# A change to a kernel

A Trainium2 kernel in raw Bass. Each change is traced through the code before it is run; then its result is given, and at the end why.

## The inputs

The reference program's inputs, by name, type and shape:

~~~text
x: float32 [3125, 256]
src: int32 [50000]
dst: int32 [50000]
edge_type_8: int32 [50000]
L0_gnn_W1: float32 [8, 256, 256]
L0_gnn_Wroot1: float32 [256, 256]
L0_gnn_b1: float32 [256]
L0_gnn_W2: float32 [8, 256, 256]
L0_gnn_Wroot2: float32 [256, 256]
L0_gnn_b2: float32 [256]
L1_gnn_W: float32 [256, 64]
L1_gnn_Wl: float32 [4, 64]
L1_gnn_Wr: float32 [4, 64]
L1_gnn_b: float32 [64]
~~~

## The kernel

This version passes the check below. Parts that the changes do not touch are left out, as marked.

~~~python
from contextlib import ExitStack
import numpy as np
import concourse.bass as bass
from concourse import mybir
F32 = mybir.dt.float32
F16 = mybir.dt.float16
I32 = mybir.dt.int32
U8 = mybir.dt.uint8
ALU = mybir.AluOpType
ACT = mybir.ActivationFunctionType
PE = mybir.EngineType.PE
DVE = mybir.EngineType.DVE
P = 128
SHIFT = 7
def build_gnn(nc, x, src, dst, etype, W1, Wroot1, b1, W2, Wroot2, b2, Wg, Wl, Wr, bg, out):
    N, D = x.shape
    E = src.shape[0]
    R = W1.shape[0]
    OD, HEADS = Wg.shape[1], Wl.shape[0]
    TILES = -(-N // P)
    TAIL = N - (TILES - 1) * P
    KH = D // P
    EP = next(p for p in range(P, 0, -1) if E % p == 0)
    EC = E // EP
    CHUNKS = -(-(E // P + TILES) // 16) * 16
    GROUPS = CHUNKS // 4
    TURNS = GROUPS // 4
    PLAIN_TURNS = 2
# ... lines 29 to 31 left out
    YC = R * D // 512
    BESIDE = {PLAIN_TURNS: ("hist", 2, 0), PLAIN_TURNS + 1: ("hist", 3, 2 * 5 * YC),
              PLAIN_TURNS + 2: ("perm", 3, 0)}
    PERM_BESIDE = 3 * 5 * YC
    assert PLAIN_TURNS + 3 == TILES // 5 and 5 * 5 * YC == EC // 4 and PERM_BESIDE % 4 == 0
    HC = TILES * R
    TW = OD + HEADS
    AW = D + HEADS
    EPS_LN, EPS_ROW, SLOPE = 1e-5, 1e-12, 0.2
    y_dram = nc.dram_tensor("y_rows", (TILES * P * R, D), F32, kind="Internal").ap()
    tab_dram = nc.dram_tensor("attention_rows", (TILES * P, TW), F32, kind="Internal").ap()
    y_tiles = y_dram.rearrange("(t p r) d -> p t (r d)", p=P, r=R)
    tab_tiles = tab_dram.rearrange("(t p) c -> p t c", p=P)
    with ExitStack() as ctx:
        def sb(name, shape, dt):
            return ctx.enter_context(nc.sbuf_tensor(name, shape, dt))
        def sem(name):
            return ctx.enter_context(nc.semaphore(name))
        bank = [ctx.enter_context(nc.psum_tensor(f"bank{i}", [P, 512], F32)) for i in range(6)]
        turn16 = [ctx.enter_context(nc.psum_tensor(f"turn16_{i}", [P, 1024], F16)) for i in range(2)]
        root_ps, turn_ps, count_ps, hist_ps = bank[2:6]
        perm_ps = [t[:, :].bitcast(F32) for t in turn16]
        iota16 = sb("iota16", [P, 512], F16)
        iota4 = sb("iota4", [P, P, 4], F16)
        lane_no = sb("lane_no", [P, 1], F32)
        ident = sb("ident", [P, P], F32)
        ident16 = sb("ident16", [P, P], F16)
        before = sb("before", [P, P], F32)
        ones = sb("ones", [P, P], F32)
        zeros16 = sb("zeros16", [P, CHUNKS], F16)
        eps_col = sb("eps_col", [P, 1], F32)
        bias1 = sb("bias1", [P, D], F32)
        bias2 = sb("bias2", [P, D], F32)
        biasg = sb("biasg", [P, OD], F32)
        xb = sb("xb", [P, TILES * D], F32)
        acc = sb("acc", [P, TILES * AW], F32)
        feed = sb("feed", [P, 5, D], F32)
        hT = sb("hT", [P, 5, D], F32)
        w_sb = sb("w_sb", [P, KH, R * D], F32)
        wroot_sb = sb("wroot_sb", [P, KH, D], F32)
        stats = sb("stats", [P, TILES, 6], F32)
        mv = sb("mv", [P, TILES, 2], F32)
        rstd = sb("rstd", [P, TILES], F32)
        rcnt = sb("rcnt", [P, HC], F32)
        wg_sb = sb("wg_sb", [P, KH, OD], F32)
        head_w = sb("head_w", [OD, OD + 2 * HEADS], F32)
        x1T = sb("x1T", [OD, 5, P], F32)
        tabst = sb("tabst", [P, TILES, TW], F32)
        el_tab = sb("el_tab", [P, TILES * HEADS], F32)
# ... lines 81 to 85 left out
        tile_f, pos, tile_rel = (lists[:, k, :] for k in range(3, 6))
        run = lists[:, 6:8, :]
# ... lines 88 to 91 left out
        cend = sb("cend", [P, TILES], F32)
        start = sb("start", [P, TILES], F32)
        tid_f = sb("tid_f", [1, CHUNKS], F32)
# ... lines 95 to 129 left out
        zbuf = sb("zbuf", [P, 4, 4, HEADS], F32)
        trash = sb("trash", [P, 4, R], F32)
        expo = rows[:, :, :].rearrange("p s d -> p (s d)")
        x_in, e_in, b_in = sem("x_in"), sem("e_in"), sem("b_in")
        w1_in, w2_in, wg_in = sem("w1_in"), sem("w2_in"), sem("wg_in")
        pool_const, const_done = sem("pool_const"), sem("const_done")
        dve_link = sem("dve_link")
        stats_done, sqrt_done = sem("stats_done"), sem("sqrt_done")
        normed = sem("normed")
        fed, turned, hT_done = sem("fed"), sem("turned"), sem("hT_done")
# ... lines 140 to 150 left out
        idx_placed, pool_passed = sem("idx_placed"), sem("pool_passed")
# ... lines 152 to 156 left out
        x1_prod, x1_out, tab_prod, tab_out = sem("x1_prod"), sem("x1_out"), sem("tab_prod"), sem("tab_out")
# ... lines 158 to 163 left out
        def at_least(eng, s, value):
            if not (isinstance(value, int) and value <= 0):
                eng.wait_ge(s, value)
        def turns(eng, step, lag, count=GROUPS, ring=4, peel=0):
            first = peel or (2 if lag >= 2 else 1)
            for i in range(first):
                for q in range(ring):
                    step(i, q)
            with eng.Fori(first, count // ring) as i:
                for q in range(ring):
                    step(i, q)
            for q in range(lag):
                step(count // ring, q)
        def item(i, q, lag, count=GROUPS, ring=4):
            i2, q2 = i + (q - lag) // ring, (q - lag) % ring
            there = not isinstance(i, int) or 0 <= ring * i2 + q2 < count
            return there, ring * i2 + q2, i2, q2
        def tile_ids(engine, o, g):
# ... lines 182 to 184 left out
            return ids
        def node_tile(t, width=D):
            return bass.ds(t * width, width)
        def block_numbers(q, n, blocks, first):
            at = first + (q * YC + n) * blocks
            return range(at, at + blocks)
        block = ctx.enter_context(nc.Block())
        @block.sync
        def _(sp):
            sp.dma_start(dst_i[:, :], dst.rearrange("(p c) -> p c", p=EP)).then_inc(e_in, 16)
            sp.dma_start(src_i[:, :], src.rearrange("(p c) -> p c", p=EP)).then_inc(e_in, 16)
            sp.dma_start(et_i[:, :], etype.rearrange("(p c) -> p c", p=EP)).then_inc(e_in, 16)
            sp.wait_ge(const_done, 1)
            sp.dma_start(xb[:, 0:(TILES - 1) * D].rearrange("p (t d) -> p t d", d=D),
                         x[0:(TILES - 1) * P, :].rearrange("(t p) d -> p t d", p=P)).then_inc(x_in, 16)
            sp.dma_start(xb[0:TAIL, (TILES - 1) * D:], x[(TILES - 1) * P:, :]).then_inc(x_in, 16)
            def load_weights(W, Wroot, done):
                for k in range(KH):
                    sp.dma_start(w_sb[:, k, :].rearrange("p (r e) -> p r e", r=R),
                                 W[:, k * P:(k + 1) * P, :].rearrange("r p e -> p r e")).then_inc(done, 16)
                sp.dma_start(wroot_sb[:, :, :], Wroot.rearrange("(k p) e -> p k e", p=P)).then_inc(done, 16)
            load_weights(W1, Wroot1, w1_in)
            sp.dma_start(bias1[:, :], b1.unsqueeze(0).broadcast_to([P, D])).then_inc(b_in, 16)
            sp.dma_start(bias2[:, :], b2.unsqueeze(0).broadcast_to([P, D])).then_inc(b_in, 16)
            sp.dma_start(biasg[:, :], bg.unsqueeze(0).broadcast_to([P, OD])).then_inc(b_in, 16)
            sp.dma_start(wg_sb[:, :, :], Wg.rearrange("(k p) e -> p k e", p=P)).then_inc(wg_in, 16)
            with nc.allow_non_contiguous_dma(reason="two 64 x 4 matrices, turned"):
                sp.dma_start(head_w[:, OD:OD + HEADS], Wr.rearrange("h o -> o h")).then_inc(wg_in, 16)
                sp.dma_start(head_w[:, OD + HEADS:], Wl.rearrange("h o -> o h")).then_inc(wg_in, 16)
            def store_y(layer):
                with sp.Fori(0, TILES) as t:
                    for n in range(YC):
                        sp.wait_ge(y_out, (t + layer * TILES) * YC + n + 1)
                        sp.dma_start(y_tiles[:, bass.ds(t, 1), n * 512:(n + 1) * 512],
                                     ystage[:, n:n + 1, :]).then_inc(y_stored[n], 16)
            store_y(0)
            sp.wait_ge(root_prod, TILES)
            load_weights(W2, Wroot2, w2_in)
            sp.wait_ge(added1, CHUNKS)
            store_y(1)
            for n in range(5):
                sp.wait_ge(tab_out, (n + 1) * TILES // 5)
                part = slice(n * TILES // 5, (n + 1) * TILES // 5)
                sp.dma_start(tab_tiles[:, part, :], tabst[:, part, :]).then_inc(tab_stored, 16)
            for t in range(0, TILES, 5):
                sp.wait_ge(out_done, t // 5 + 1)
                last = t + 5 >= TILES
                full = TILES - 1 - t if last else 5
                sp.dma_start(out[t * P:(t + full) * P, :].rearrange("(t p) d -> p t d", p=P),
                             xb[:, t * D:(t + full) * D].rearrange("p (t d) -> p t d", d=D)).then_inc(out_stored, 16)
                if last:
                    sp.dma_start(out[(TILES - 1) * P:, :], xb[0:TAIL, (TILES - 1) * D:]).then_inc(out_stored, 16)
            sp.wait_ge(out_stored, 16 * (-(-TILES // 5) + 1))
        @block.gpsimd
        def _(pool):
            pool.iota(iota16[:, :], [[1, 512]], base=0, channel_multiplier=0,
                      allow_small_or_imprecise_dtypes=True).then_inc(pool_const, 1)
            pool.iota(iota4[:, :, :], [[1, P], [0, 4]], base=0, channel_multiplier=0,
                      allow_small_or_imprecise_dtypes=True).then_inc(pool_const, 1)
            pool.iota(lane_no[:, :], [[1, 1]], base=0, channel_multiplier=1,
                      allow_small_or_imprecise_dtypes=True).then_inc(pool_const, 1)
            def feed_tiles(phase):
                def step(i, q):
                    t = 5 * i + q
                    if phase != 1:
                        pool.wait_ge(normed, t + 1 + phase // 2 * TILES)
                    at_least(pool, turned, t - 4 + phase * TILES)
                    pool.tensor_copy(feed[:, q, :], acc[:, node_tile(t)]).then_inc(fed, 1)
                turns(pool, step, 0, TILES, 5)
            def gather(layer, o, table, ring, used):
                def place(q, g):
                    pool.tensor_copy(idx_ring[:, 4 * q:4 * q + 4], o.idx[:, bass.ds(4 * g, 4)]).then_inc(idx_placed, 1)
                def step(i, q):
                    g = 8 * i + q
                    at_least(pool, used, g - 3)
                    pool.wait_ge(idx_placed, g + 1 + layer * (GROUPS + 1))
                    pool.sem_inc(pool_passed, 1)
                    for u in range(4):
                        if u == 2:
                            place((q + 1) % 8, g + 1)
                        s = 4 * (q % 4) + u
                        pool.indirect_dma_start(
                            out=ring[:, s, :], out_offset=None, in_=table,
                            in_offset=bass.IndirectOffsetOnAxis(ap=idx_ring[:, 4 * q + u:4 * q + u + 1], axis=0),
                        ).then_inc(landed[s], 16)
                place(0, 0)
                turns(pool, step, 0, GROUPS, 8)
            feed_tiles(0)
            pool.wait_ge(order_done, 1)
            for n in range(YC):
                pool.wait_ge(y_stored[n], 16 * TILES)
            gather(0, by_dst, y_dram, rows, summed1)
            pool.wait_ge(added1, CHUNKS)
            feed_tiles(1)
            for n in range(YC):
                pool.wait_ge(y_stored[n], 32 * TILES)
            gather(1, by_dst, y_dram, rows, summed2)
            feed_tiles(2)
            pool.wait_ge(order_done, 2)
            pool.wait_ge(tab_stored, 80)
            gather(2, by_src, tab_dram, arows, rhs_done)
            for n in range(5):
                pool.wait_ge(plus_done, n + 1)
                xs = xb[:, 5 * n * D:5 * (n + 1) * D]
                pool.tensor_tensor(xs, xs, expo[:, (n % 2) * 5 * D:(n % 2 + 1) * 5 * D], ALU.add).then_inc(out_done, 1)
        @block.tensor
        def _(pe):
            def turn_tile(i, q, phase):
                there, t, _, tq = item(i, q, 0, TILES, 5)
                if there:
                    pe.wait_ge(fed, t + 1 + phase * TILES)
                    at_least(pe, hT_done, t + phase * TILES)
                    for k in range(KH):
                        last = pe.transpose(turn_ps[:, k * P:(k + 1) * P], feed[:, tq, k * P:(k + 1) * P], ident[:, :])
                    last.then_inc(turned, 1)
            def product_tile(i, q, layer, beside=None):
                there, t, _, tq = item(i, q, 1, TILES, 5)
                if there:
                    pe.wait_ge(hT_done, t + 1 + layer * TILES)
                    for n in range(YC):
                        at_least(pe, y_out, (t + layer * TILES) * YC + n - 1)
                        for k in range(KH):
                            last = pe.matmul(bank[n % 2][:, :], hT[:, tq, k * P:(k + 1) * P],
                                             w_sb[:, k, n * 512:(n + 1) * 512], start=(k == 0), stop=(k == KH - 1))
                        last.then_inc(y_prod, 1)
                        if beside:
                            beside(n)
                    at_least(pe, root_out, t + layer * TILES)
                    for k in range(KH):
                        last = pe.matmul(root_ps[:, 0:D], hT[:, tq, k * P:(k + 1) * P], wroot_sb[:, k, :],
                                         start=(k == 0), stop=(k == KH - 1))
                    last.then_inc(root_prod, 1)
# ... lines 317 to 331 left out
            def open_sum(ps, width):
                pe.matmul(ps[:, 0:width], zeros16[:, 0:P], zeros16[:, 0:width], start=True, stop=False,
                          skip_group_check=True)
            def sum_counts(n):
                pe.wait_ge(counts_ready, n + 1)
                at_least(pe, counts_read, n)
                pe.matmul(count_ps[:, 0:TILES], ones[0:EP, :], n_in[:, :], start=True, stop=True)
                pe.matmul(count_ps[:, TILES:2 * TILES], before[0:EP, :], n_in[:, :],
                          start=True, stop=True).then_inc(counts_summed, 1)
            pe.wait_ge(const_done, 1)
            sum_counts(0)
            pe.wait_ge(w1_in, 16 * (KH + 1))
            def layer1(i, q):
                turn_tile(i, q, 0)
                product_tile(i, q, 0)
            for q in range(5):
                layer1(0, q)
            with pe.Fori(1, PLAIN_TURNS) as i:
                for q in range(5):
                    layer1(i, q)
            for i, (kind, blocks, first) in BESIDE.items():
                if first == 0:
                    if kind == "hist":
                        open_sum(hist_ps, HC)
                    else:
                        open_sum(perm_ps[0], CHUNKS)
                        open_sum(perm_ps[1], CHUNKS)
                def beside(q, n):
                    for c4 in block_numbers(q, n, blocks, first):
                        (histogram if kind == "hist" else permute)(c4, c4 % 4)
# ... lines 362 to 405 left out
            def layer2(i, q):
                turn_tile(i, q, 1)
                product_tile(i, q, 1)
# ... lines 409 to 417 left out
            def step2(i, q):
                there, g, gi, gq = item(i, q, 1)
                if there:
                    sum_rows(g, gi, gq, 1, hot2, added2, summed2)
                    permute(g + GROUPS, gq)
            turns(pe, step2, 1)
            pe.wait_ge(wg_in, 48)
            def table_rows(i, q):
                turn_tile(i, q, 2)
                there, t, _, tq = item(i, q, 1, TILES, 5)
                if there:
                    pe.wait_ge(hT_done, t + 1 + 2 * TILES)
                    at_least(pe, x1_out, t)
                    for k in range(KH):
                        last = pe.matmul(bank[0][0:OD, 0:P], wg_sb[:, k, :], hT[:, tq, k * P:(k + 1) * P],
                                         start=(k == 0), stop=(k == KH - 1))
                    last.then_inc(x1_prod, 1)
                there, t, _, tq = item(i, q, 2, TILES, 5)
                if there:
                    pe.wait_ge(x1_out, t + 1)
                    at_least(pe, tab_out, t)
                    pe.matmul(bank[1][:, 0:TW + HEADS], x1T[:, tq, :], head_w[:, :],
                              start=True, stop=True).then_inc(tab_prod, 1)
            turns(pe, table_rows, 2, TILES, 5)
            pe.wait_ge(tab_out, TILES)
            pe.wait_ge(order_done, 2)
            def step3(i, q):
                there, g, gi, gq = item(i, q, 4)
                if there:
                    pe.wait_ge(rhs_done, g + 1)
                    pe.wait_ge(hot3_w, g + 1)
                    for u in range(4):
                        s = 4 * gq + u
                        at_least(pe, added3, 4 * (g - 1) + u + 1)
                        last = pe.matmul(bank[u][:, 0:AW], hot[:, s, :], arhs[:, s, :], start=True, stop=True)
                        last.then_inc(summed3, 1)
                there, g, _, gq = item(i, q, 1)
                if there:
                    look_up(g, gq, tile_ids(PE, by_src, g), el_tab, HEADS, hotT3, z_done, looked3)
                there, g, _, gq = item(i, q, 0)
                if there:
                    turn_hot(g, gq, hot3, hotT3, turnT3)
            turns(pe, step3, 4)
        @block.scalar
        def _(act):
            def square_roots(n):
                act.wait_ge(stats_done, n + 1)
                act.activation(rstd[:, :], mv[:, :, 1], ACT.Sqrt, bias=eps_col[:, 0:1]).then_inc(sqrt_done, 1)
            def turned_out(i, q, phase):
                there, t, _, tq = item(i, q, 0, TILES, 5)
                if there:
                    act.wait_ge(turned, t + 1 + phase * TILES)
                    if phase < 2:
                        at_least(act, root_prod, t - 4 + phase * TILES)
                    else:
                        at_least(act, x1_prod, t - 4)
                    act.activation(hT[:, tq, :], turn_ps[:, 0:D], ACT.Relu).then_inc(hT_done, 1)
            def pieces_out(i, q, layer, beside=None):
                there, t, _, tq = item(i, q, 1, TILES, 5)
                if there:
                    for n in range(YC):
                        act.wait_ge(y_prod, (t + layer * TILES) * YC + n + 1)
                        at_least(act, y_stored[n], 16 * (t + layer * TILES))
                        act.activation(ystage[:, n, :], bank[n % 2][:, :], ACT.Copy).then_inc(y_out, 1)
                        if beside:
                            beside(n)
                    act.wait_ge(root_prod, t + 1 + layer * TILES)
                    act.activation(acc[:, node_tile(t)], root_ps[:, 0:D], ACT.Copy).then_inc(root_out, 1)
            def high_lanes(g, b, o, before_):
                act.wait_ge(perm_lane, g + before_ + 1)
                for u in range(4):
                    last = act.activation(lanes_hi[:, b, :, u], lanes[:, b, :, u], ACT.Copy,
                                          scale=o.hi[:, bass.ds(4 * g + u, 1)])
                last.then_inc(perm_hi, 1)
            act.wait_ge(const_done, 1)
            square_roots(0)
            def layer1(i, q):
                turned_out(i, q, 0)
                pieces_out(i, q, 0)
            for q in range(5):
                layer1(0, q)
            with act.Fori(1, PLAIN_TURNS + 2) as i:
                for q in range(5):
                    layer1(i, q)
            _, blocks, first = BESIDE[PLAIN_TURNS + 2]
            def beside(q, n):
                for c4 in block_numbers(q, n, blocks, first):
                    high_lanes(c4, c4 % 4, by_dst, 0)
# ... lines 506 to 512 left out
            def hot_turned(g, gq, turned_, used):
                act.wait_ge(turned_, g + 1)
                at_least(act, used, g - 1)
                return act.activation(hotT[:, gq % 2, :], turn16[gq % 2][:, 0:512], ACT.Copy)
# ... lines 517 to 529 left out
            def layer2(i, q):
                turned_out(i, q, 1)
                pieces_out(i, q, 1)
            turns(act, layer2, 1, TILES, 5)
            turns(act, lambda i, q: high_lanes(4 * i + q, q, by_src, GROUPS), 0)
            square_roots(1)
            def table_rows(i, q):
                turned_out(i, q, 2)
                there, t, _, tq = item(i, q, 1, TILES, 5)
                if there:
                    act.wait_ge(x1_prod, t + 1)
                    at_least(act, tab_prod, t - 4)
                    act.activation(x1T[:, tq, :], bank[0][0:OD, 0:P], ACT.Copy).then_inc(x1_out, 1)
            turns(act, table_rows, 1, TILES, 5, 2)
            def step3(i, q):
                there, g, _, gq = item(i, q, 2)
                if there:
                    act.wait_ge(z_done, g + 1)
                    at_least(act, summed3, 4 * (g - 3))
                    act.activation(arhs[:, 4 * gq:4 * gq + 4, D:AW], zbuf[:, gq, :, :], ACT.Exp).then_inc(e_done, 1)
                    act.activation(hot[:, 4 * gq:4 * gq + 4, :], hot16[:, 4 * gq:4 * gq + 4, :],
                                   ACT.Copy).then_inc(hot3_w, 1)
                there, g, _, gq = item(i, q, 0)
                if there:
                    hot_turned(g, gq, turnT3, looked3).then_inc(hotT3, 1)
            turns(act, step3, 2)
            for n in range(5):
# ... lines 557 to 563 left out
                act.wait_ge(below, 2 * n + 2)
                act.activation(e5, e5, ACT.Copy, bias=-1.0).then_inc(exp_done, 1)
        @block.vector
        def _(dve):
            linked = [0]
            def link(ins):
                linked[0] += 1
                ins.then_inc(dve_link, 1)
                dve.wait_ge(dve_link, linked[0])
            def norm_tiles(n):
                with dve.Fori(0, TILES) as t:
                    dve.bn_stats(stats[:, bass.ds(t, 1), :].rearrange("p a b -> p (a b)"), xb[:, node_tile(t)])
                link(dve.drain())
                for t in range(TILES):
                    dve.bn_aggr(mv[:, t, :], stats[:, t, :])
                link(dve.drain())
                dve.nop().then_inc(stats_done, 1)
                dve.wait_ge(sqrt_done, n + 1)
                link(dve.reciprocal(rstd[:, :], rstd[:, :]))
                with dve.Fori(0, TILES) as t:
                    dve.tensor_scalar(acc[:, node_tile(t)], xb[:, node_tile(t)],
                                      mv[:, bass.ds(t, 1), 0:1].rearrange("p a b -> p (a b)"),
                                      rstd[:, bass.ds(t, 1)], ALU.subtract, ALU.mult).then_inc(normed, 1)
            real = slice(0, EC)
            def conv_row():
                link(dve.scalar_tensor_tensor(out=tmp_i[:, real], in0=src_i[:, :], scalar=float(R), in1=et_i[:, :],
                                              op0=ALU.mult, op1=ALU.add))
                return tmp_i[:, real]
            def count(n, o, key, payload):
                link(dve.tensor_scalar(tmp_i[:, real], key, SHIFT, None, ALU.arith_shift_right))
                link(dve.tensor_copy(tile_f[:, real], tmp_i[:, real]))
                at_least(dve, counts_summed, n)
                for k in range(TILES):
                    dve.tensor_scalar(o.member[:, k, :], tile_f[:, :], float(k), None, ALU.is_equal, ALU.add,
                                      accum_out=n_in[:, k:k + 1])
                link(dve.drain())
                dve.nop().then_inc(counts_ready, 1)
                link(dve.tensor_scalar(low_i[:, real], key, P - 1, None, ALU.bitwise_and))
                if n == 0:
                    link(dve.tensor_copy(low16[:, real], low_i[:, real]))
                    link(dve.scalar_tensor_tensor(out=tile_rel[:, real], in0=tile_f[:, real], scalar=float(R),
                                                  in1=et_i[:, :], op0=ALU.mult, op1=ALU.add))
                row = payload()
                link(dve.tensor_scalar(tmp2_i[:, real], row, 4, None, ALU.arith_shift_right))
                link(dve.tensor_copy(o.hi[:, real], tmp2_i[:, real]))
                link(dve.tensor_scalar(tmp2_i[:, real], row, 15, None, ALU.bitwise_and))
                link(dve.scalar_tensor_tensor(out=pos[:, real], in0=tmp2_i[:, real], scalar=float(P),
                                              in1=low_i[:, real], op0=ALU.mult, op1=ALU.add))
                link(dve.tensor_scalar(o.lo[:, real], pos[:, real], 1.0, None, ALU.add))
            def place(n, o):
                dve.wait_ge(counts_summed, n + 1)
                link(dve.tensor_scalar(tot_i[:, :], count_ps[:, 0:TILES], float(P - 1), None, ALU.add))
                link(dve.tensor_scalar(tot_i[:, :], tot_i[:, :], SHIFT, None, ALU.arith_shift_right))
                link(dve.tensor_copy(nch[:, :], tot_i[:, :]))
                link(dve.tensor_tensor_scan(cend[:, :], nch[:, :], zeros16[:, 0:TILES], 0.0, ALU.add, ALU.add))
                link(dve.tensor_tensor(start[:, :], cend[:, :], nch[:, :], ALU.subtract))
                link(dve.scalar_tensor_tensor(out=start[:, :], in0=start[:, :], scalar=float(P),
                                              in1=count_ps[:, TILES:2 * TILES], op0=ALU.mult, op1=ALU.add))
                dve.nop().then_inc(counts_read, 1)
                link(dve.tensor_scalar(start[:, :], start[:, :], -1.0, None, ALU.add))
                link(dve.memset(pos[:, :], -1.0))
                link(dve.memset(tid_f[:, :], 0.0))
                for k in range(TILES):
                    link(dve.tensor_tensor_scan(run[:, k % 2, :], o.member[:, k, :], zeros16[0:EP, :],
                                                start[0:EP, k:k + 1], ALU.add, ALU.add))
                    link(dve.copy_predicated(pos[:, :], o.member[:, k, :], run[:, k % 2, :]))
                    link(dve.scalar_tensor_tensor(out=tid_f[:, :], in0=iota16[0:1, 0:CHUNKS], scalar=cend[0:1, k:k + 1],
                                                  in1=tid_f[:, :], op0=ALU.is_ge, op1=ALU.add))
                link(dve.tensor_scalar(o.tid[:, :], tid_f[:, :], float(TILES - 1), None, ALU.min))
                link(dve.tensor_copy(tmp_i[:, :], pos[:, :]))
                link(dve.tensor_scalar(tmp2_i[:, :], tmp_i[:, :], SHIFT, None, ALU.arith_shift_right))
                link(dve.tensor_copy(o.chunk[:, :], tmp2_i[:, :]))
                link(dve.tensor_scalar(tmp2_i[:, :], tmp_i[:, :], P - 1, None, ALU.bitwise_and))
                link(dve.tensor_copy(o.lane[:, :], tmp2_i[:, :]))
            def four(columns, g):
                return columns[:, bass.ds(4 * g, 4)].unsqueeze(1).broadcast_to([EP, P, 4])
            def columns(g, b, o, before_):
                at_least(dve, perm_used, g + before_ - 3)
                dve.tensor_tensor(lanes[:, b, :, :], iota4[0:EP, :, :], four(o.lane, g),
                                  ALU.is_equal).then_inc(perm_lane, 1)
                for u in range(4):
                    dve.tensor_scalar(wide[:, 4 * b + u, :], iota16[0:EP, 0:CHUNKS], o.chunk[:, bass.ds(4 * g + u, 1)],
                                      None, ALU.is_equal)
                dve.wait_ge(perm_lane, g + before_ + 1)
                dve.tensor_tensor(lanes_lo[:, b, :, :], lanes[:, b, :, :], four(o.lo, g),
                                  ALU.mult).then_inc(perm_ready, 1)
            def finish_order(o, n):
                dve.wait_ge(perm_used, GROUPS * (n + 1))
                hi, lo = perm_ps[0][:, 0:CHUNKS], perm_ps[1][:, 0:CHUNKS]
                link(dve.tensor_scalar(slot_i[:, :], lo, -1.0, 0.0, ALU.add, ALU.max))
                link(dve.tensor_scalar(slot2_i[:, :], slot_i[:, :], SHIFT, None, ALU.arith_shift_right))
                link(dve.scalar_tensor_tensor(out=o.idx[:, 0:CHUNKS], in0=hi, scalar=16.0, in1=slot2_i[:, :],
                                              op0=ALU.mult, op1=ALU.add))
                link(dve.tensor_scalar(empty[:, :], lo, 0.0, None, ALU.is_equal))
                link(dve.tensor_scalar(slot2_i[:, :], slot_i[:, :], P - 1, None, ALU.bitwise_and))
                link(dve.scalar_tensor_tensor(out=o.loc[:, :], in0=empty[:, :], scalar=-float(P), in1=slot2_i[:, :],
                                              op0=ALU.mult, op1=ALU.add))
                if n == 0:
                    link(dve.tensor_scalar(slot2_i[:, :], o.idx[:, 0:CHUNKS], R - 1, None, ALU.bitwise_and))
                    link(dve.tensor_copy(et_f[:, :], slot2_i[:, :]))
                dve.nop().then_inc(order_done, 1)
# ... lines 665 to 676 left out
            link(dve.tensor_scalar(before[:, :], iota16[:, 0:P], lane_no[:, 0:1], None, ALU.is_gt))
            link(dve.tensor_scalar(head_w[:, 0:OD], iota16[0:OD, 0:OD], lane_no[0:OD, 0:1], None, ALU.is_equal))
            dve.nop().then_inc(const_done, 1)
            dve.wait_ge(e_in, 48)
            count(0, by_dst, dst_i[:, :], conv_row)
            dve.wait_ge(x_in, 32)
            norm_tiles(0)
            place(0, by_dst)
            dve.wait_ge(b_in, 48)
            def hist_block(i, b):
                g = 4 * i + b
                at_least(dve, hist_used, g - 3)
                dve.tensor_tensor(lanes[:, b, :, :], iota4[0:EP, :, :], four(low16, g), ALU.is_equal)
                for u in range(4):
                    last = dve.tensor_scalar(wide[:, 4 * b + u, 0:HC], iota16[0:EP, 0:HC],
                                             tile_rel[:, bass.ds(4 * g + u, 1)], None, ALU.is_equal)
                last.then_inc(hist_ready, 1)
# ... lines 694 to 706 left out
            def add_sum(g, u, ids, source, added, target, width):
                at_least(dve, added, 4 * g + u)
                to = target[:, node_tile(ids[u], width)]
                dve.tensor_tensor(to, source, to, ALU.add).then_inc(added, 1)
            def conv_sum(gq, u):
                return bank[2 * (gq % 2) + u // 2][:, (u % 2) * D:(u % 2 + 1) * D]
# ... lines 713 to 737 left out
            dve.wait_ge(added1, CHUNKS)
            count(1, by_src, src_i[:, :], lambda: dst_i[:, :])
            place(1, by_src)
            with dve.Fori(0, TILES) as t:
                dve.tensor_tensor(xb[:, node_tile(t)], xb[:, node_tile(t)], bias2[:, :], ALU.add)
            link(dve.drain())
            def root2(i, q):
                t = 5 * i + q
                dve.wait_ge(root_out, t + 1 + TILES)
                dve.tensor_tensor(xb[:, node_tile(t)], acc[:, node_tile(t)], xb[:, node_tile(t)], ALU.add)
            turns(dve, root2, 0, TILES, 5)
            link(dve.drain())
            def step2(i, q):
                here, g, _, gq = item(i, q, 0)
                there2, g2, _, gq2 = item(i, q, 2)
                if there2:
                    ids = tile_ids(DVE, by_dst, g2)
                if here:
                    at_least(dve, summed2, g - 3)
                if there2:
                    dve.wait_ge(summed2, g2 + 1)
                for u in range(4):
                    if here:
                        last = dve.tensor_scalar(hot[:, 4 * gq + u, :], iota16[:, 0:P],
                                                 by_dst.loc[:, bass.ds(4 * g + u, 1)],
                                                 weight[:, bass.ds(4 * g + u, 1)], ALU.is_equal, ALU.mult)
                        if u == 3:
                            last.then_inc(hot2, 1)
                    if there2:
                        add_sum(g2, u, ids, conv_sum(gq2, u), added2, xb, D)
                if here:
                    columns(g, gq, by_src, GROUPS)
            turns(dve, step2, 2)
            dve.wait_ge(added2, CHUNKS)
            norm_tiles(1)
            finish_order(by_src, 1)
            def table_rows(i, q):
                t = 5 * i + q
                dve.wait_ge(tab_prod, t + 1)
                dve.tensor_copy(tabst[:, bass.ds(t, 1), :].rearrange("p a c -> p (a c)"), bank[1][:, 0:TW])
                dve.tensor_copy(el_tab[:, node_tile(t, HEADS)], bank[1][:, TW:TW + HEADS]).then_inc(tab_out, 1)
            turns(dve, table_rows, 0, TILES, 5)
            dve.wait_ge(fed, 3 * TILES)
            link(dve.memset(acc[:, :], 0.0))
            def scores(g, gi, gq):
                for u in range(4):
                    dve.wait_ge(landed[4 * gq + u], 16 * (gi + 1 + 2 * TURNS))
                dve.wait_ge(looked3, g + 1)
                at_least(dve, e_done, g - 3)
                dve.tensor_tensor(zbuf[:, gq, :, :],
                                  bank[4 + gq % 2][:, 0:4 * HEADS].rearrange("p (u h) -> p u h", u=4),
                                  arows[:, 4 * gq:4 * gq + 4, OD:TW], ALU.add).then_inc(z_sum, 1)
                dve.wait_ge(z_sum, g + 1)
                zf = zbuf[:, gq, :, :].rearrange("p u h -> p (u h)")
                dve.scalar_tensor_tensor(out=zf, in0=zf, scalar=SLOPE, in1=zf, op0=ALU.mult,
                                         op1=ALU.max).then_inc(z_done, 1)
            def step3(i, q):
                here, g, _, gq = item(i, q, 0)
                there2, g2, gi2, gq2 = item(i, q, 2)
                there3, g3, _, gq3 = item(i, q, 3)
                there5, g5, _, gq5 = item(i, q, 5)
                if there5:
                    ids = tile_ids(DVE, by_src, g5)
                if here:
                    at_least(dve, hot3_w, g - 3)
                for u in range(4):
                    if here:
                        ins = dve.tensor_scalar(hot16[:, 4 * gq + u, :], iota16[:, 0:P],
                                                by_src.loc[:, bass.ds(4 * g + u, 1)], None, ALU.is_equal)
                        if u == 3:
                            ins.then_inc(hot3, 1)
                    if there5:
                        dve.wait_ge(summed3, 4 * g5 + u + 1)
                        add_sum(g5, u, ids, bank[u][:, 0:AW], added3, acc, AW)
                    if there3:
                        s = 4 * gq3 + u
                        dve.wait_ge(e_done, g3 + 1)
                        ins = dve.tensor_tensor(
                            arhs[:, s, 0:D].rearrange("p (h o) -> p h o", h=HEADS),
                            arows[:, s, 0:OD].unsqueeze(1).broadcast_to([P, HEADS, OD]),
                            arhs[:, s, D:AW].unsqueeze(2).broadcast_to([P, HEADS, OD]), ALU.mult)
                        if u == 3:
                            ins.then_inc(rhs_done, 1)
                    if there2 and u == 1:
                        scores(g2, gi2, gq2)
# ... lines 823 to 842 left out
_INS = ["x", "src", "dst", "edge_type_8", "L0_gnn_W1", "L0_gnn_Wroot1", "L0_gnn_b1", "L0_gnn_W2", "L0_gnn_Wroot2",
        "L0_gnn_b2", "L1_gnn_W", "L1_gnn_Wl", "L1_gnn_Wr", "L1_gnn_b"]
def kernel(**inputs):
# ... lines 846 to 849 left out
    for name in _INS:
        a = np.ascontiguousarray(inputs[name])
        arrays[f"in_{name}"] = a
        args.append(nc.dram_tensor(f"in_{name}", a.shape, mybir.dt.from_np(a.dtype), kind="ExternalInput").ap())
    shape = inputs["x"].shape
    args.append(nc.dram_tensor("out_0", shape, F32, kind="ExternalOutput").ap())
# ... lines 856 to 859 left out
~~~

## The check

Each version is built for the chip and then run in the instruction-level simulator with its race detector on. The run must end, and the outputs must be finite and agree with the reference within bounds. A version can fail by a data race, a semaphore race, a deadlock, NaN or inf, wrong values, a read of memory that it has not written, or a refusal by the build. The simulator fills memory that was never written with NaN and refuses most reads of bytes that still belong to an earlier tile. The race detector takes semaphore waits and drains, with what follows from them, as order. Queue order serves between TensorE's matmuls and transposes, except in the row-tile case below; on another engine it does not order a compute instruction's write after an earlier compute instruction's read, whatever the distance. It also counts as data races, when nothing orders them, two engines on one PSUM bank and 32-partition quadrant, reads included; two matmuls from different row tiles of one tiling mode into one bank and quadrant; and two Pool instructions in which different Q7 cores both read or both write the same 16 partitions, the cores being counted from each operand's start partition. A wait on an engine's compute instruction covers its earlier compute instructions. Most reads of SBUF or PSUM bytes last written under another tensor's name are refused, padding included.

## Change 1, to the kernel above

~~~diff
--- before.py
+++ after.py
@@ -50,6 +50,7 @@
         bank = [ctx.enter_context(nc.psum_tensor(f"bank{i}", [P, 512], F32)) for i in range(6)]
         turn16 = [ctx.enter_context(nc.psum_tensor(f"turn16_{i}", [P, 1024], F16)) for i in range(2)]
         root_ps, turn_ps, count_ps, hist_ps = bank[2:6]
+        x1_ps, tab_ps = (bank[0], bank[1]), (bank[2], bank[4])
         perm_ps = [t[:, :].bitcast(F32) for t in turn16]
         iota16 = sb("iota16", [P, 512], F16)
         iota4 = sb("iota4", [P, P, 4], F16)
@@ -71,6 +72,7 @@
         wroot_sb = sb("wroot_sb", [P, KH, D], F32)
         stats = sb("stats", [P, TILES, 6], F32)
         mv = sb("mv", [P, TILES, 2], F32)
+        warm = sb("warm", [P, 1], F32)
         rstd = sb("rstd", [P, TILES], F32)
         rcnt = sb("rcnt", [P, HC], F32)
         wg_sb = sb("wg_sb", [P, KH, OD], F32)
@@ -130,7 +132,7 @@
         zbuf = sb("zbuf", [P, 4, 4, HEADS], F32)
         trash = sb("trash", [P, 4, R], F32)
         expo = rows[:, :, :].rearrange("p s d -> p (s d)")
-        x_in, e_in, b_in = sem("x_in"), sem("e_in"), sem("b_in")
+        x_first, x_in, e_in, b_in = sem("x_first"), sem("x_in"), sem("e_in"), sem("b_in")
         w1_in, w2_in, wg_in = sem("w1_in"), sem("w2_in"), sem("wg_in")
         pool_const, const_done = sem("pool_const"), sem("const_done")
         dve_link = sem("dve_link")
@@ -191,19 +193,22 @@
         block = ctx.enter_context(nc.Block())
         @block.sync
         def _(sp):
+            def load_x(first, last, done):
+                sp.dma_start(xb[:, first * D:last * D].rearrange("p (t d) -> p t d", d=D),
+                             x[first * P:last * P, :].rearrange("(t p) d -> p t d", p=P)).then_inc(done, 16)
+            load_x(0, 5, x_first)
             sp.dma_start(dst_i[:, :], dst.rearrange("(p c) -> p c", p=EP)).then_inc(e_in, 16)
             sp.dma_start(src_i[:, :], src.rearrange("(p c) -> p c", p=EP)).then_inc(e_in, 16)
             sp.dma_start(et_i[:, :], etype.rearrange("(p c) -> p c", p=EP)).then_inc(e_in, 16)
-            sp.wait_ge(const_done, 1)
-            sp.dma_start(xb[:, 0:(TILES - 1) * D].rearrange("p (t d) -> p t d", d=D),
-                         x[0:(TILES - 1) * P, :].rearrange("(t p) d -> p t d", p=P)).then_inc(x_in, 16)
-            sp.dma_start(xb[0:TAIL, (TILES - 1) * D:], x[(TILES - 1) * P:, :]).then_inc(x_in, 16)
             def load_weights(W, Wroot, done):
                 for k in range(KH):
                     sp.dma_start(w_sb[:, k, :].rearrange("p (r e) -> p r e", r=R),
                                  W[:, k * P:(k + 1) * P, :].rearrange("r p e -> p r e")).then_inc(done, 16)
                 sp.dma_start(wroot_sb[:, :, :], Wroot.rearrange("(k p) e -> p k e", p=P)).then_inc(done, 16)
             load_weights(W1, Wroot1, w1_in)
+            sp.wait_ge(const_done, 1)
+            load_x(5, TILES - 1, x_in)
+            sp.dma_start(xb[0:TAIL, (TILES - 1) * D:], x[(TILES - 1) * P:, :]).then_inc(x_in, 16)
             sp.dma_start(bias1[:, :], b1.unsqueeze(0).broadcast_to([P, D])).then_inc(b_in, 16)
             sp.dma_start(bias2[:, :], b2.unsqueeze(0).broadcast_to([P, D])).then_inc(b_in, 16)
             sp.dma_start(biasg[:, :], bg.unsqueeze(0).broadcast_to([P, OD])).then_inc(b_in, 16)
@@ -246,8 +251,8 @@
             def feed_tiles(phase):
                 def step(i, q):
                     t = 5 * i + q
-                    if phase != 1:
-                        pool.wait_ge(normed, t + 1 + phase // 2 * TILES)
+                    if phase == 0:
+                        pool.wait_ge(normed, t + 1)
                     at_least(pool, turned, t - 4 + phase * TILES)
                     pool.tensor_copy(feed[:, q, :], acc[:, node_tile(t)]).then_inc(fed, 1)
                 turns(pool, step, 0, TILES, 5)
@@ -267,6 +272,7 @@
                             out=ring[:, s, :], out_offset=None, in_=table,
                             in_offset=bass.IndirectOffsetOnAxis(ap=idx_ring[:, 4 * q + u:4 * q + u + 1], axis=0),
                         ).then_inc(landed[s], 16)
+                at_least(pool, idx_placed, layer * (GROUPS + 1))
                 place(0, 0)
                 turns(pool, step, 0, GROUPS, 8)
             feed_tiles(0)
@@ -279,7 +285,6 @@
             for n in range(YC):
                 pool.wait_ge(y_stored[n], 32 * TILES)
             gather(1, by_dst, y_dram, rows, summed2)
-            feed_tiles(2)
             pool.wait_ge(order_done, 2)
             pool.wait_ge(tab_stored, 80)
             gather(2, by_src, tab_dram, arows, rhs_done)
@@ -339,13 +344,14 @@
                 pe.matmul(count_ps[:, TILES:2 * TILES], before[0:EP, :], n_in[:, :],
                           start=True, stop=True).then_inc(counts_summed, 1)
             pe.wait_ge(const_done, 1)
-            sum_counts(0)
             pe.wait_ge(w1_in, 16 * (KH + 1))
             def layer1(i, q):
                 turn_tile(i, q, 0)
                 product_tile(i, q, 0)
             for q in range(5):
                 layer1(0, q)
+                if q == 2:
+                    sum_counts(0)
             with pe.Fori(1, PLAIN_TURNS) as i:
                 for q in range(5):
                     layer1(i, q)
@@ -427,16 +433,16 @@
                 there, t, _, tq = item(i, q, 1, TILES, 5)
                 if there:
                     pe.wait_ge(hT_done, t + 1 + 2 * TILES)
-                    at_least(pe, x1_out, t)
+                    at_least(pe, x1_out, t if tq == 0 else t - 1)
                     for k in range(KH):
-                        last = pe.matmul(bank[0][0:OD, 0:P], wg_sb[:, k, :], hT[:, tq, k * P:(k + 1) * P],
+                        last = pe.matmul(x1_ps[tq % 2][0:OD, 0:P], wg_sb[:, k, :], hT[:, tq, k * P:(k + 1) * P],
                                          start=(k == 0), stop=(k == KH - 1))
                     last.then_inc(x1_prod, 1)
                 there, t, _, tq = item(i, q, 2, TILES, 5)
                 if there:
                     pe.wait_ge(x1_out, t + 1)
-                    at_least(pe, tab_out, t)
-                    pe.matmul(bank[1][:, 0:TW + HEADS], x1T[:, tq, :], head_w[:, :],
+                    at_least(pe, tab_out, t if tq == 0 else t - 1)
+                    pe.matmul(tab_ps[tq % 2][:, 0:TW + HEADS], x1T[:, tq, :], head_w[:, :],
                               start=True, stop=True).then_inc(tab_prod, 1)
             turns(pe, table_rows, 2, TILES, 5)
             pe.wait_ge(tab_out, TILES)
@@ -460,9 +466,10 @@
             turns(pe, step3, 4)
         @block.scalar
         def _(act):
-            def square_roots(n):
+            def square_roots(n, first, last):
                 act.wait_ge(stats_done, n + 1)
-                act.activation(rstd[:, :], mv[:, :, 1], ACT.Sqrt, bias=eps_col[:, 0:1]).then_inc(sqrt_done, 1)
+                act.activation(rstd[:, first:last], mv[:, first:last, 1], ACT.Sqrt,
+                               bias=eps_col[:, 0:1]).then_inc(sqrt_done, 1)
             def turned_out(i, q, phase):
                 there, t, _, tq = item(i, q, 0, TILES, 5)
                 if there:
@@ -476,11 +483,11 @@
                 there, t, _, tq = item(i, q, 1, TILES, 5)
                 if there:
                     for n in range(YC):
+                        if beside:
+                            beside(n)
                         act.wait_ge(y_prod, (t + layer * TILES) * YC + n + 1)
                         at_least(act, y_stored[n], 16 * (t + layer * TILES))
                         act.activation(ystage[:, n, :], bank[n % 2][:, :], ACT.Copy).then_inc(y_out, 1)
-                        if beside:
-                            beside(n)
                     act.wait_ge(root_prod, t + 1 + layer * TILES)
                     act.activation(acc[:, node_tile(t)], root_ps[:, 0:D], ACT.Copy).then_inc(root_out, 1)
             def high_lanes(g, b, o, before_):
@@ -490,12 +497,15 @@
                                           scale=o.hi[:, bass.ds(4 * g + u, 1)])
                 last.then_inc(perm_hi, 1)
             act.wait_ge(const_done, 1)
-            square_roots(0)
+            act.activation(warm[:, :], eps_col[:, :], ACT.Sqrt)
+            square_roots(0, 0, 5)
             def layer1(i, q):
                 turned_out(i, q, 0)
                 pieces_out(i, q, 0)
             for q in range(5):
                 layer1(0, q)
+                if q == 2:
+                    square_roots(1, 5, TILES)
             with act.Fori(1, PLAIN_TURNS + 2) as i:
                 for q in range(5):
                     layer1(i, q)
@@ -532,15 +542,31 @@
                 pieces_out(i, q, 1)
             turns(act, layer2, 1, TILES, 5)
             turns(act, lambda i, q: high_lanes(4 * i + q, q, by_src, GROUPS), 0)
-            square_roots(1)
+            square_roots(2, 0, 5)
             def table_rows(i, q):
                 turned_out(i, q, 2)
                 there, t, _, tq = item(i, q, 1, TILES, 5)
                 if there:
                     act.wait_ge(x1_prod, t + 1)
                     at_least(act, tab_prod, t - 4)
-                    act.activation(x1T[:, tq, :], bank[0][0:OD, 0:P], ACT.Copy).then_inc(x1_out, 1)
-            turns(act, table_rows, 1, TILES, 5, 2)
+                    act.activation(x1T[:, tq, :], x1_ps[tq % 2][0:OD, 0:P], ACT.Copy).then_inc(x1_out, 1)
+                there, t, _, tq = item(i, q, 2, TILES, 5)
+                if there:
+                    act.wait_ge(tab_prod, t + 1)
+                    act.activation(tabst[:, bass.ds(t, 1), :].rearrange("p a c -> p (a c)"),
+                                   tab_ps[tq % 2][:, 0:TW], ACT.Copy)
+                    act.activation(el_tab[:, node_tile(t, HEADS)], tab_ps[tq % 2][:, TW:TW + HEADS],
+                                   ACT.Copy).then_inc(tab_out, 1)
+            for q in range(5):
+                table_rows(0, q)
+            square_roots(3, 5, TILES)
+            for q in range(5):
+                table_rows(1, q)
+            with act.Fori(2, TILES // 5) as i:
+                for q in range(5):
+                    table_rows(i, q)
+            table_rows(TILES // 5, 0)
+            table_rows(TILES // 5, 1)
             def step3(i, q):
                 there, g, _, gq = item(i, q, 2)
                 if there:
@@ -570,20 +596,32 @@
                 linked[0] += 1
                 ins.then_inc(dve_link, 1)
                 dve.wait_ge(dve_link, linked[0])
-            def norm_tiles(n):
-                with dve.Fori(0, TILES) as t:
-                    dve.bn_stats(stats[:, bass.ds(t, 1), :].rearrange("p a b -> p (a b)"), xb[:, node_tile(t)])
+            def norm_tiles(n, first, last, place_):
+                with dve.Fori(first // 5, last // 5) as i:
+                    for q in range(5):
+                        t = 5 * i + q
+                        dve.bn_stats(stats[:, bass.ds(t, 1), :].rearrange("p a b -> p (a b)"), xb[:, node_tile(t)])
                 link(dve.drain())
-                for t in range(TILES):
+                for t in range(first, last):
                     dve.bn_aggr(mv[:, t, :], stats[:, t, :])
                 link(dve.drain())
                 dve.nop().then_inc(stats_done, 1)
                 dve.wait_ge(sqrt_done, n + 1)
-                link(dve.reciprocal(rstd[:, :], rstd[:, :]))
-                with dve.Fori(0, TILES) as t:
-                    dve.tensor_scalar(acc[:, node_tile(t)], xb[:, node_tile(t)],
+                link(dve.reciprocal(rstd[:, first:last], rstd[:, first:last]))
+                def normalise(i, q):
+                    t = 5 * i + q
+                    to, signal = place_(t, q)
+                    dve.tensor_scalar(to, xb[:, node_tile(t)],
                                       mv[:, bass.ds(t, 1), 0:1].rearrange("p a b -> p (a b)"),
-                                      rstd[:, bass.ds(t, 1)], ALU.subtract, ALU.mult).then_inc(normed, 1)
+                                      rstd[:, bass.ds(t, 1)], ALU.subtract, ALU.mult).then_inc(signal, 1)
+                with dve.Fori(first // 5, last // 5) as i:
+                    for q in range(5):
+                        normalise(i, q)
+            def to_acc(t, q):
+                return acc[:, node_tile(t)], normed
+            def to_feed(t, q):
+                dve.wait_ge(turned, t - 4 + 2 * TILES)
+                return feed[:, q, :], fed
             real = slice(0, EC)
             def conv_row():
                 link(dve.scalar_tensor_tensor(out=tmp_i[:, real], in0=src_i[:, :], scalar=float(R), in1=et_i[:, :],
@@ -623,12 +661,26 @@
                 link(dve.tensor_scalar(start[:, :], start[:, :], -1.0, None, ALU.add))
                 link(dve.memset(pos[:, :], -1.0))
                 link(dve.memset(tid_f[:, :], 0.0))
+                base = linked[0]
+                def scan(k):
+                    if k >= 2:
+                        dve.wait_ge(dve_link, base + 3 * k - 3)
+                    linked[0] += 1
+                    dve.tensor_tensor_scan(run[:, k % 2, :], o.member[:, k, :], zeros16[0:EP, :],
+                                           start[0:EP, k:k + 1], ALU.add, ALU.add).then_inc(dve_link, 1)
+                scan(0)
                 for k in range(TILES):
-                    link(dve.tensor_tensor_scan(run[:, k % 2, :], o.member[:, k, :], zeros16[0:EP, :],
-                                                start[0:EP, k:k + 1], ALU.add, ALU.add))
-                    link(dve.copy_predicated(pos[:, :], o.member[:, k, :], run[:, k % 2, :]))
-                    link(dve.scalar_tensor_tensor(out=tid_f[:, :], in0=iota16[0:1, 0:CHUNKS], scalar=cend[0:1, k:k + 1],
-                                                  in1=tid_f[:, :], op0=ALU.is_ge, op1=ALU.add))
+                    if k + 1 < TILES:
+                        scan(k + 1)
+                    dve.wait_ge(dve_link, base + max(3 * k, 1))
+                    linked[0] += 1
+                    dve.copy_predicated(pos[:, :], o.member[:, k, :], run[:, k % 2, :]).then_inc(dve_link, 1)
+                    if k:
+                        dve.wait_ge(dve_link, base + 3 * k + 1)
+                    linked[0] += 1
+                    dve.scalar_tensor_tensor(out=tid_f[:, :], in0=iota16[0:1, 0:CHUNKS], scalar=cend[0:1, k:k + 1],
+                                             in1=tid_f[:, :], op0=ALU.is_ge, op1=ALU.add).then_inc(dve_link, 1)
+                dve.wait_ge(dve_link, linked[0])
                 link(dve.tensor_scalar(o.tid[:, :], tid_f[:, :], float(TILES - 1), None, ALU.min))
                 link(dve.tensor_copy(tmp_i[:, :], pos[:, :]))
                 link(dve.tensor_scalar(tmp2_i[:, :], tmp_i[:, :], SHIFT, None, ALU.arith_shift_right))
@@ -677,10 +729,12 @@
             link(dve.tensor_scalar(before[:, :], iota16[:, 0:P], lane_no[:, 0:1], None, ALU.is_gt))
             link(dve.tensor_scalar(head_w[:, 0:OD], iota16[0:OD, 0:OD], lane_no[0:OD, 0:1], None, ALU.is_equal))
             dve.nop().then_inc(const_done, 1)
+            dve.wait_ge(x_first, 16)
+            norm_tiles(0, 0, 5, to_acc)
             dve.wait_ge(e_in, 48)
             count(0, by_dst, dst_i[:, :], conv_row)
             dve.wait_ge(x_in, 32)
-            norm_tiles(0)
+            norm_tiles(1, 5, TILES, to_acc)
             place(0, by_dst)
             dve.wait_ge(b_in, 48)
             def hist_block(i, b):
@@ -738,8 +792,10 @@
             dve.wait_ge(added1, CHUNKS)
             count(1, by_src, src_i[:, :], lambda: dst_i[:, :])
             place(1, by_src)
-            with dve.Fori(0, TILES) as t:
-                dve.tensor_tensor(xb[:, node_tile(t)], xb[:, node_tile(t)], bias2[:, :], ALU.add)
+            with dve.Fori(0, TILES // 5) as i:
+                for q in range(5):
+                    at_tile = xb[:, node_tile(5 * i + q)]
+                    dve.tensor_tensor(at_tile, at_tile, bias2[:, :], ALU.add)
             link(dve.drain())
             def root2(i, q):
                 t = 5 * i + q
@@ -747,6 +803,7 @@
                 dve.tensor_tensor(xb[:, node_tile(t)], acc[:, node_tile(t)], xb[:, node_tile(t)], ALU.add)
             turns(dve, root2, 0, TILES, 5)
             link(dve.drain())
+            link(dve.memset(acc[:, :], 0.0))
             def step2(i, q):
                 here, g, _, gq = item(i, q, 0)
                 there2, g2, _, gq2 = item(i, q, 2)
@@ -769,16 +826,9 @@
                     columns(g, gq, by_src, GROUPS)
             turns(dve, step2, 2)
             dve.wait_ge(added2, CHUNKS)
-            norm_tiles(1)
+            norm_tiles(2, 0, 5, to_feed)
+            norm_tiles(3, 5, TILES, to_feed)
             finish_order(by_src, 1)
-            def table_rows(i, q):
-                t = 5 * i + q
-                dve.wait_ge(tab_prod, t + 1)
-                dve.tensor_copy(tabst[:, bass.ds(t, 1), :].rearrange("p a c -> p (a c)"), bank[1][:, 0:TW])
-                dve.tensor_copy(el_tab[:, node_tile(t, HEADS)], bank[1][:, TW:TW + HEADS]).then_inc(tab_out, 1)
-            turns(dve, table_rows, 0, TILES, 5)
-            dve.wait_ge(fed, 3 * TILES)
-            link(dve.memset(acc[:, :], 0.0))
             def scores(g, gi, gq):
                 for u in range(4):
                     dve.wait_ge(landed[4 * gq + u], 16 * (gi + 1 + 2 * TURNS))
~~~

### Trace

1. Hunks in order.
- `x1_ps`, `tab_ps` name banks 0/1 and 2/4.
- `warm` and semaphore `x_first` are new.
- SP loads x tiles 0..4 first and weights before the `const_done` wait, then tiles 5..23 and the tail.
- Pool: `feed_tiles(2)` removed; `idx_placed` wait added before `place(0, 0)`.
- PE: `sum_counts(0)` moved after `layer1(0, 2)`; table rows double-buffered.
- ACT: square roots in four parts; `beside` before the piece copy; table copies moved here.
- DVE: `norm_tiles` split in four, layer 2 writing `feed`; `place` scans pipelined; the `acc` memset moved before step2; `table_rows` removed.

2. Sizes. `PLAIN_TURNS + 3 == TILES // 5` gives 5, and the fives in the loops fit TILES = 25. The single-trip `Fori(0, 1)` resembles `Fori(1, PLAIN_TURNS)`, also one trip. `Fori(1, 5)` covers tiles 5..24.

3. Loads. Does the early x load meet an initialising write? The setup lines are left out; the last tile's rows past `TAIL` are the ones no DMA fills, and tail and tiles 5..23 remain behind `const_done`. No printed write touches tiles 0..4. `x_in` still reaches 32, and `x_first` reaches 16 from one DMA. Weight buffers have no printed earlier writer.

4. First-layer start. DVE: norm(0) raises `stats_done` to 1 and waits `sqrt_done` 1; ACT supplies it after `warm`. `warm` is never read. `eps_col` is set in unprinted lines, presumably before `const_done`; the Sqrt form without a bias resembles the existing Relu and Exp calls. `normed` reaches 5, so Pool feeds tiles 0..4.
PE runs turns 0,1,2 and products 0,1, then waits `counts_ready` 1. DVE's `count(0)` needs nothing from PE (`counts_summed` 0), so that arrives. ACT after `layer1(0, 2)` waits `stats_done` 2; its tile-1 pieces need `root_prod` 2, which PE issued before `sum_counts`. DVE reaches norm(1) without needing `counts_summed`; `place(0)` is the first to wait for it. No cycle.

5. `rstd`, `mv`, `stats`. Slices 0:5 and 5:25 are disjoint between parts. Part 2 rewrites 0:5 after DVE drains, and ACT's write waits `stats_done` 3, raised by a nop after them. Reciprocal is linked. Part 3 waits 4 in the same way.

6. `place` semaphore arithmetic. Increments relative to `base`: scan0=1, scan1=2, copy0=3, stt0=4, scan2=5, copy1=6, stt1=7, scan3=8, copy2=9, stt2=10. So scan k is 3k-1, copy k is 3k+3, stt k is 3k+4; at k=24 without a scan, copy is 74 and stt 75.
Scan k waits 3k-3, exactly copy k-2, the last reader of its `run` half. Copy k waits 3k: scan k is 3k-1 and copy k-1 is 3k; copy0 waits 1. Stt k waits 3k+1, stt k-1. At k=24, copy waits 72 and stt 73, both right. The final wait is 75. Vector's queue is strict FIFO per the Trainium skill's TensorE page, and one engine raises `dve_link`, so no other increment can meet these waits.

7. ACT `beside` moved ahead. Could ACT wait on a permutation that needs its own copy? Piece m takes blocks 3m..3m+2. `columns(3m+2)` needs `perm_used` 3m-1, meaning blocks through 3m-2, which PE does in `beside` m-1. Product m-1 needs only `y_out` m-2, and ACT has already copied m-1. The first perm block follows the hist blocks, whose PE products need only older copies. DVE's order in the left-out lines is unseen; the printed waits form no cycle.

8. `acc` memset. Readers and writers before it: Pool `feed_tiles(1)`, ACT root copies, DVE root2. root2 waits `root_out` 50, which follows `root_prod`, `hT_done`, `turned` and `fed` 50, and a linked drain follows. After it, norms 2 and 3 write `feed`, not `acc`, so the zeros survive until step3. The memset is linked.

9. `feed` and `fed` from two engines. Can a PE wait be met by either? Pool's 50 increments precede DVE's first through the same `root_out` 50 chain. DVE's t=0 waits `turned` 46, t=5 waits 51 (transpose of tile 0), t=24 waits 70, so each slot's reader is finished. PE waits 51..75 see only DVE increments.

10. Table pipeline progress. norm(3) waits `sqrt_done` 4, which ACT raises after `table_rows(0, 4)`: that needs `turned` 55, `x1_prod` 4, `tab_prod` 3. PE's (0,4) turns tile 4, multiplies tile 3, and does table 2 with `x1_out` 3 and `tab_out` 1; ACT gave these in (0,3) and (0,2). Only tiles 0..4 are needed, which norm(2) fed. PE then waits `fed` 56 in (1,0), after issuing all of that. The loop does not close.
A middle trip, t=12, tq=2: x1 and table slot 0, last used at t=10; the wait of t-1=11 covers it. t=10, tq=0 follows t=9, tq=4, same slot; the wait is t=10. t=11, tq=1: slot 1 last used at 8; the wait of 10 covers it. Last: ACT's `table_rows(5, 0)` does x1 24 and table 23; (5,1) does table 24. `tab_out` ends at 25.

11. Banks. Banks 0..3 held step2 sums whose readers ended with `added2`, before `fed` 51. Bank 4 was read by `place(1)`, earlier on DVE. `finish_order` reads only the two `turn16` banks. PE waits `tab_out` 25 before step3 writes banks 0..3 and the lookup banks; this covers every ACT read.

12. Removed waits. DVE loses `tab_prod` 25 and `fed` 75. Step3's first `hot16` writes follow `added2` and `finish_order`; its scores wait `looked3`, its adds `summed3`, and PE reaches either only after `tab_out` 25. Pool loses `feed_tiles(2)`: the final `place` of gather 1 and `place(0, 0)` of gather 2 both write slot 0, and `idx_placed` 2*(GROUPS+1) orders them. Counts are 1+GROUPS per layer, so it is reachable. Older index reads are covered by `order_done` 2, after `added2`. SP and PE take `tabst` and `el_tab` behind `tab_out`, raised on the second ACT copy, which covers the first.

13. Weighing. No printed line gives a fault. The riskiest access is DVE's write of `feed` while Pool once owned it; `root_out` 50 in root2 and `turned` t+46 close it. Remaining doubt lies in the unprinted initialisation and DVE order around the permutation blocks. The forecast is a pass.

Verdict before the run: it passes the check (chance of passing: 82 in 100).

### Result

The version passed the check.

## Why change 1 passed

A near version failed with a semaphore race:

~~~text
SemaphoreRace: DVE (I-7156) waits for semaphore $100 x_in >= 16, which can be met by SP (I-52) (incremented it to 16) and also by SP (I-60) (incremented it to 32): on hardware the wait may pass after either.
~~~

From that version to this one (the hunks that bear on the fault; 2 others are left out):

~~~diff
--- before.py
+++ after.py
@@ -133,5 +133,5 @@
         trash = sb("trash", [P, 4, R], F32)
         expo = rows[:, :, :].rearrange("p s d -> p (s d)")
-        x_in, e_in, b_in = sem("x_in"), sem("e_in"), sem("b_in")
+        x_first, x_in, e_in, b_in = sem("x_first"), sem("x_in"), sem("e_in"), sem("b_in")
         w1_in, w2_in, wg_in = sem("w1_in"), sem("w2_in"), sem("wg_in")
         pool_const, const_done = sem("pool_const"), sem("const_done")
@@ -194,8 +194,8 @@
         @block.sync
         def _(sp):
-            def load_x(first, last):
+            def load_x(first, last, done):
                 sp.dma_start(xb[:, first * D:last * D].rearrange("p (t d) -> p t d", d=D),
-                             x[first * P:last * P, :].rearrange("(t p) d -> p t d", p=P)).then_inc(x_in, 16)
-            load_x(0, 5)
+                             x[first * P:last * P, :].rearrange("(t p) d -> p t d", p=P)).then_inc(done, 16)
+            load_x(0, 5, x_first)
             sp.dma_start(dst_i[:, :], dst.rearrange("(p c) -> p c", p=EP)).then_inc(e_in, 16)
             sp.dma_start(src_i[:, :], src.rearrange("(p c) -> p c", p=EP)).then_inc(e_in, 16)
@@ -208,5 +208,5 @@
             load_weights(W1, Wroot1, w1_in)
             sp.wait_ge(const_done, 1)
-            load_x(5, TILES - 1)
+            load_x(5, TILES - 1, x_in)
             sp.dma_start(xb[0:TAIL, (TILES - 1) * D:], x[(TILES - 1) * P:, :]).then_inc(x_in, 16)
             sp.dma_start(bias1[:, :], b1.unsqueeze(0).broadcast_to([P, D])).then_inc(b_in, 16)
@@ -732,9 +730,9 @@
             link(dve.tensor_scalar(head_w[:, 0:OD], iota16[0:OD, 0:OD], lane_no[0:OD, 0:1], None, ALU.is_equal))
             dve.nop().then_inc(const_done, 1)
-            dve.wait_ge(x_in, 16)
+            dve.wait_ge(x_first, 16)
             norm_tiles(0, 0, 5, to_acc)
             dve.wait_ge(e_in, 48)
             count(0, by_dst, dst_i[:, :], conv_row)
-            dve.wait_ge(x_in, 48)
+            dve.wait_ge(x_in, 32)
             norm_tiles(1, 5, TILES, to_acc)
             place(0, by_dst)
~~~

The easiest place to break was the early start on x. `norm_tiles(0, 0, 5, to_acc)` must see tiles 0 to 4 while SP still issues the rest.

In the near version all three x loads raised `x_in`, to 48 in total, and DVE waited for 16. DVE signals `const_done` just before that wait, and SP's own `const_done` wait comes before `load_x(5, TILES - 1)`. So nothing holds the second load back until DVE has passed its wait. The message names this: `x_in >= 16` can be met by SP (I-52), to 16, and by SP (I-60), to 32. I-52 is likely the first x load and I-60 the load of tiles 5 to 23.

The deciding rule comes from the message. The Trainium skill's page on DMA bandwidth and descriptors gives the chip side: a DMA's 16 counts arrive engine by engine, so two in flight on one semaphore can fill each other's count before either has landed.

Here `load_x(0, 5, x_first)` is the only increment of `x_first`, and `dve.wait_ge(x_first, 16)` asks for its full total. The other two loads raise `x_in` to exactly the 32 that `dve.wait_ge(x_in, 32)` asks for. Neither wait can be met by a different mix. The chip itself was not run.

The trace in hindsight. The forecast was right. Step 3 decided the place the near version exposes: `x_first` "reaches 16 from one DMA" and `x_in` reaches 32. It gave the counts without the rule that makes them matter, and step 13 ranked the `feed` write as the riskiest access instead.

The recount of step 6 holds: with 25 tiles, copy 24 is 74, the last `tid_f` update is 75, and their waits are 72 and 73.

Step 3's view of initialising writes to `xb`, step 4's "presumably before `const_done`" for `eps_col`, and step 7's DVE order rested on left-out lines. The simulator pass settles those doubts for the checker only.

To carry over. When one DMA load is split so that a consumer can start on the first part, check that each wait asks for the full total of every DMA that may already be in flight on its semaphore; a partial threshold needs its own semaphore or an order that holds the later DMA back.
